# A change to a kernel

A Trainium2 kernel in raw Bass. Each change is traced through the code before it is run; then its result is given, and at the end why.

## The inputs

The reference program's inputs, by name, type and shape:

~~~text
L0_attn_x: float32 [4, 2048, 512]
L0_attn_W_kv_down: float32 [512, 128]
L0_attn_W_k_up: float32 [128, 512]
L0_attn_W_v_up: float32 [128, 512]
L0_attn_W_q: float32 [512, 512]
L0_attn_W_q_rope: float32 [512, 32]
L0_attn_W_k_rope: float32 [128, 32]
L0_attn_W_o: float32 [512, 512]
L0_ffn_W_r: float32 [512, 512]
L0_ffn_W_k: float32 [512, 512]
L0_ffn_W_v: float32 [512, 512]
L0_ffn_mu_r: float32 [512]
L0_ffn_mu_k: float32 [512]
L0_c: float32 [4, 512]
L0_wmod: float32 [512, 3072]
~~~

## The kernel

This version passes the check below. Parts that the changes do not touch are left out, as marked.

~~~python
from contextlib import ExitStack
import concourse.bass as bass
from concourse import mybir
F32 = mybir.dt.float32
F32R = mybir.dt.float32r
ALU = mybir.AluOpType
ACT = mybir.ActivationFunctionType
AX_X = mybir.AxisListType.X
P = 128
NB, T, D = 4, 2048, 512
NH, HD, DR = 16, 32, 32
DC = 128
CH = 512
NCH = NB * T // CH
TCH = T // CH
NC = D // P
TB = CH // P
GH = P // HD
NG = NH // GH
NU = NG * NB
# ... lines 21 to 27 left out
def waits(eng, *pairs):
    pairs = [(sem, v if isinstance(v, int) else eng.snap(v)) for sem, v in pairs]
    for sem, v in pairs:
        eng.wait_ge(sem, v)
def wait_alone(eng, sem, value, mark):
    eng.wait_ge(sem, value)
    eng.sem_inc(mark, 1)
def three_pass(mm, out, stat, mov, first=True, last=True):
    mm(out, stat[0], mov[0], start=first, stop=False)
# ... lines 37 to 58 left out
    sb = lambda n, s, d: ctx.enter_context(nc.sbuf_tensor("prj_" + n, s, d))
# ... lines 60 to 71 left out
        sb = lambda n, s: ctx.enter_context(nc.sbuf_tensor("mod_" + n, s, F32))
        return sb("wmod", [P, 6, NC, D]), sb("xn", [P, TB, D]), sb("rows", [NB, 4, D]), gates
def modulation_buffers(nc, ctx, under_operands):
# ... lines 75 to 77 left out
    for n in ("c_t", "e_t", "s_t"):
        mod[n] = ctx.enter_context(nc.sbuf_tensor("mod_" + n, [P, NC, NB], F32))
    for n in ("c_in", "e_done", "v_chain", "s_ready", "col_ready", "row_ready", "rows_ready", "mod_done",
              "gate_ready", "gate_stored", "fill", "filled", "w_hi", "w_lo"):
        mod[n] = ctx.enter_context(nc.semaphore("mod_" + n))
    mod["w_in"] = [ctx.enter_context(nc.semaphore(f"mod_w_in{part}")) for part in range(6)]
    return mod
def projection(nc, keep, dram, scratch, prj, ops):
    with ExitStack() as ctx:
        sb = lambda n, s, d: ctx.enter_context(nc.sbuf_tensor("prj_" + n, s, d))
        sem = lambda n: ctx.enter_context(nc.semaphore("prj_" + n))
# ... lines 89 to 106 left out
        bn_done, mv_done, veps_done, rstd_done = sem("bn_done"), sem("mv_done"), sem("veps_done"), sem("rstd_done")
        xn_ready, t_ready, hf_ready = sem("xn_ready"), sem("t_ready"), sem("hf_ready")
        hhi_ready, hlo_ready = sem("hhi_ready"), sem("hlo_ready")
        grp_ready, hi_ready = sem("grp_ready"), sem("hi_ready")
        rot_mul, rot_sum, rot_hi, rot_lo = sem("rot_mul"), sem("rot_sum"), sem("rot_hi"), sem("rot_lo")
        taken = [sem(f"taken{s}") for s in range(4)]
# ... lines 113 to 118 left out
        UPTO = {g: 2 * i + 2 for i, g in enumerate(("q1", "k0", "q2", "k1", "q3", "k2"))}
        UPTO["k3"] = len(DIAGONAL)
        UPTO.update({f"v{m}": len(DIAGONAL) + 1 + 4 * (m + 1) for m in range(TB)})
        FROM = dict(zip(UPTO, [0, *UPTO.values()]))
# ... lines 123 to 127 left out
        gate_ready, gate_stored, fill, filled = (mod[n] for n in ("gate_ready", "gate_stored", "fill", "filled"))
# ... lines 129 to 135 left out
        IDX = {g: i for i, g in enumerate(GRP)}
        USES = [len(range(s, NGRP, 4)) for s in range(4)]
        HI = {g: i + 1 for i, g in enumerate(g for g in GRP if g not in ("qr", "kr") and g[0] != "v")}
# ... lines 139 to 146 left out
        sp_mark, dve_mark = sem("sp_mark"), sem("dve_mark")
# ... lines 148 to 208 left out
        def _(dve):
# ... lines 210 to 222 left out
            def gated_linear():
                dve.wait_ge(e_done, 1)
                link(dve.tensor_scalar(e_t[:], e_t[:], 1.0, None, ALU.add))
# ... lines 226 to 230 left out
            def take_columns(two):
                dve.wait_ge(col_ready, two[-1] + 1)
                for i in two:
                    for b in range(NB):
                        counted(dve.tensor_scalar(keep["mod"][:, i, :, b * TCH:(b + 1) * TCH],
                                                  col_bank(i)[:, :, b:b + 1].broadcast_to([P, NC, TCH]), float(i % 2), None, ALU.add))
# ... lines 237 to 244 left out
            def gates():
                link(dve.scalar_tensor_tensor(out=gabs, in0=graw, scalar=-1.0, in1=graw, op0=ALU.mult, op1=ALU.max))
                link(dve.tensor_scalar(graw, graw, 0.0, 2.0, ALU.is_ge, ALU.mult))
                link(dve.tensor_scalar(graw, graw, -1.0, None, ALU.add))
# ... lines 249 to 254 left out
            def layernorm(n):
# ... lines 256 to 262 left out
                dve.tensor_scalar(veps[:], mv[:, :, 1], EPS, None, ALU.add).then_inc(veps_done, 1)
# ... lines 264 to 270 left out
            def modulate(n, reuse):
                for c in range(NC):
# ... lines 273 to 275 left out
                    dve.tensor_scalar(h_f[:, c, :], ps_t[:, c, :], keep["mod"][:, 1, c, bass.ds(n, 1)],
                                      keep["mod"][:, 0, c, bass.ds(n, 1)], ALU.mult, ALU.add).then_inc(hf_ready, 1)
            def rotate(g, j, n, reuse):
# ... lines 279 to 290 left out
                dve.tensor_tensor(rot_f[:, j, :], rot_a[:, j, :], rot_b, ALU.add).then_inc(rot_sum, 1)
# ... lines 292 to 302 left out
            def maxima_ahead(g):
                for seq in range(FROM[g], UPTO[g]):
# ... lines 305 to 315 left out
                    dve.tensor_tensor_reduce(ps_t[:, seq % TB, 0:width], ps_t[:, seq % TB, 0:width], keep["mask_qk"][:, CH - width:CH],
                                             1.0, MASKED, ALU.add, ALU.max, top).then_inc(piece_taken, 1)
# ... lines 318 to 428 left out
        def _(pool):
# ... lines 430 to 446 left out
            pool.memset(keep["ident_f"][:], 0.0).then_inc(fill, 1)
            pool.memset(keep["mask_qk"][:], 0.0).then_inc(fill, 1)
            pool.wait_ge(fill, 2)
            pool.affine_select(out=keep["ident_f"][:], in_=keep["ident_f"][:], compare_op=ALU.not_equal, fill=1.0,
                               base=0, pattern=[[-1, P]], channel_multiplier=1).then_inc(filled, 1)
            pool.affine_select(out=keep["mask_qk"][:, CH - P:CH], in_=keep["mask_qk"][:, CH - P:CH], compare_op=ALU.is_ge, fill=MASKED,
                               base=0, pattern=[[-1, P]], channel_multiplier=1).then_inc(filled, 1)
# ... lines 454 to 459 left out
        def _(pe):
# ... lines 461 to 480 left out
            def over_channels(g, w, lo_col, width, n):
                pe.wait_ge(*bank_free(g, n))
                for c in range(NC):
                    if IDX[g] == 0:
                        pe.wait_ge(hlo_ready, NC * n + c + 1)
                    last = three_pass(mm, ps[0:width, IDX[g] % 4, :],
                                      [a[:, c, lo_col:lo_col + width] for a in w], [a[:, c, :] for a in h],
                                      first=(c == 0), last=(c == NC - 1))
# ... lines 489 to 509 left out
                       start=True, stop=True).then_inc(piece_ready, 1)
            def body(n, nxt):
                product_q = lambda g: over_channels(f"q{g}", w_q, g * P, P, n)
                product_k = lambda g: from_latent(f"k{g}", [a[:, 0, g * P:(g + 1) * P] for a in w_up], [a[:] for a in ckv], P, n)
                if n == 0:
                    pe.wait_ge(w_lo, 1)
                over_channels("c", w_down, 0, DC, n)
                if n == 0:
                    pe.wait_ge(w_lo, len(prj["weights"]))
                over_channels("qr", w_qr, 0, 2 * DR, n)
                product_q(0)
                pe.wait_ge(*was_taken("c", n))
                from_latent("kr", [a[:] for a in w_kr], [a[:] for a in ckv], 2 * DR, n)
                ahead = (lambda g: None) if nxt else maxima_ahead
                product_q(1)
                ahead("q1")
                product_k(0)
                ahead("k0")
                product_q(2)
                ahead("q2")
                product_k(1)
                ahead("k1")
                if nxt:
                    transposes(n + 1, True)
                product_q(3)
                ahead("q3")
                product_k(2)
                ahead("k2")
                product_k(3)
                ahead("k3")
                for m in range(TB):
                    from_latent(f"v{m}", [a[:, m * P:(m + 1) * P] for a in ckv], [a[:, 1, :] for a in w_up], P, n)
                    ahead(f"v{m}")
            pe.wait_ge(s_ready, 1)
            row_product(0)
            row_product(1)
            pe.wait_ge(filled, 2)
            transposes(0, False)
            columns((0, 1))
            row_product(3)
            pe.wait_ge(rows_ready, 1)
            row_product(4)
            pe.wait_ge(rows_ready, 2)
            row_product(2)
            pe.wait_ge(mod_done, 1)
            row_product(5)
            columns((2, 3))
            for n in range(0, NCH - 1):
                body(n, True)
            body(NCH - 1, False)
STEPS = [TB * (j + 1) for j in range(TCH)]
# ... lines 561 to 584 stand in the diff
        owners = owners_of(u, j)
        mine = [i for i, o in enumerate(owners) if o == "G"]
        if j == 0:
            made.append((j, "head"))
        for n, i in enumerate(mine):
            if n:
                made.append((j, i))
            read_by[j, i] = len(made) + (n == 0)
    return made, read_by
def max_pieces(j):
# ... lines 595 to 605 stand in the diff
    for s in due:
        j = max(j for j in range(TCH) if FIRST[j] <= s)
        own += GH * step_width(s) * (2 if SHARE_OF[j][s - FIRST[j]] == "T" else 1)
    return own / CH + GH * any(FIRST[j] == (2 * m) % NSTEP for j in range(TCH))
PIECE, CLOSING = 2.8, 19
def deal(items, pairs, late, early):
    closes = lambda m: CLOSING * any((FIRST[j] + STEPS[j] + 2 + CLOSE_LATER[j]) % NSTEP == 2 * m for j in range(TCH))
    share = lambda rho, m: max(0.0, (rho * streams(m) - closes(m)) / (PIECE - rho))
    low, high = 0.0, PIECE - 0.01
    for _ in range(60):
        rho = (low + high) / 2
        low, high = (rho, high) if sum(share(rho, m % (NSTEP // 2)) for m in pairs) < len(items) else (low, rho)
    out, seen = {}, 0.0
    for m in pairs:
        for half in (0, 1):
            done = round(seen)
            seen += share(high, m % (NSTEP // 2)) / 2
            some = items[done:round(seen)]
            for n, it in enumerate(some):
                at = (2 * m + half + (n + 0.5) / len(some) - 2 * pairs[0]) / (2 * len(pairs))
                out.setdefault(int(2 * pairs[0] + late + at * (2 * len(pairs) - late - early)), []).append(it)
    assert sum(map(len, out.values())) == len(items)
    return out
def maximum_plan():
    plan = {t: [] for t in range(NU * NSTEP + 1)}
    half = NSTEP // 2
    for u in range(NU):
        part = {(j, kc): [(u, *it) for it in max_pieces(j) if it[-1] == kc] for j in range(TCH) for kc in range(j + 1)}
        if u == 0:
            spans = [(part[1, 1], range(0, 1)), (part[2, 0] + part[2, 1] + part[2, 2], range(2, 5)),
                     (sum((part[3, kc] for kc in range(TCH)), []), range(5, 11))]
        else:
            order = ((0, 0), (1, 0), (2, 0), (1, 1), (2, 1), (2, 2), (3, 0), (3, 1), (3, 2), (3, 3))
            spans = [(sum((part[p] for p in order), []), range(half * u - half + 12, half * u + 11))]
        for items, pairs in spans:
            for t, some in deal(items, pairs, *((0.6, 1.0) if u else (0, 0))).items():
                plan[t] += some
    for t in range(NU * NSTEP - 1, -1, -1):
        for it in plan[t]:
            if it[2] != "turn" and it[1:] == max_pieces(it[1])[-1]:
                plan[t + 1].append((*it[:2], "turn"))
    return plan
def low_queries(u, j):
    return 1 if (u, j) == (NU - 1, TCH - 1) else (TCH * u + j) % QB_RING
def operands(nc, ctx):
    sb = lambda n, s, d: ctx.enter_context(nc.sbuf_tensor("att_" + n, s, d))
    sems = lambda n: [ctx.enter_context(nc.semaphore(f"att_{n}{j}")) for j in range(TCH)]
    maxima_held = {"piece_max": sb("piece_max", [P, TCH, GH * TB, TCH], F32), "row_max": sb("row_max", [P, TCH, GH * TB], F32),
                   "neg_max": sb("neg_max", [GH * TB, TCH, P], F32R)}
    return {"k_a": sb("k_a", [P, GH, T], F32R), "v": sb("v", [P, TCH, TB, P], F32),
            "q_a": [sb(f"q_a{j}", [P, GH, CH], F32R) for j in range(2)],
# ... lines 657 to 659 left out
            **{n: ctx.enter_context(nc.semaphore("att_" + n)) for n in ("piece_ready", "piece_taken", "max_ready")},
            **{n: ctx.enter_context(nc.semaphore("prj_" + n)) for n in ("st_q", "st_k", "st_v", "st_r")}}
def raw_views(nc):
    with ExitStack() as ctx:
        ctx.enter_context(nc.sbuf_tensor("under_raw", [P, TCH * (GH * TB * (TCH + 1) + P) + GH * T + TCH * TB * P], F32))
        names = ("w_o", "w_r", "w_v", "w_k", "att")
        return {n: ctx.enter_context(nc.sbuf_tensor("raw_" + n, [P, NC, D], F32)) for n in names}
def late_operands(nc, ctx, ops):
    sb = lambda n: ctx.enter_context(nc.sbuf_tensor("att_" + n, [P, GH, CH], F32R))
    ops["q_a"].append(sb("q_a2"))
    ops["k_next"] = sb("k_next")
    ops["w_in"] = [ctx.enter_context(nc.semaphore(f"ffn_w_in_{a}")) for a in "orkv"]
    ops["att_in"] = ctx.enter_context(nc.semaphore("ffn_att_in"))
    for name in ("w_turned", "w_hi", "w_lo", "wo_hi", "wo_lo", "att_hi", "att_lo", "o_stored"):
        ops[name] = ctx.enter_context(nc.semaphore("ffn_" + name))
def last_stage_views(nc):
    with ExitStack() as ctx:
        sb = lambda n, s, d: ctx.enter_context(nc.sbuf_tensor("ffn_" + n, s, d))
        sb("under_att", [P, 2 * GH * CH + GH * T], F32)
        att = sb("att_hi", [P, NG, CH], F32R), sb("att_lo", [P, NG, CH], F32R)
        return att, ctx.enter_context(nc.psum_tensor("ffn_ps_t2", [P, NC, CH], F32))
def output_weight(ops):
    return [ops["k_a"][:, part, :].rearrange("p (c n) -> p c n", c=NC) for part in (0, 1)]
def receptance_weight(ops):
    return [ops["k_a"][:, part, :].rearrange("p (c n) -> p c n", c=NC) for part in (2, 3)]
def operand_loads(sp, scratch, ops, k_b=None, kb_in=None):
    heads = {a: scratch[a].rearrange("n (h r) t -> n r h t", h=GH) for a in ("q_hi", "q_lo", "k_hi", "k_lo")}
    def rotary(a, i):
        return scratch[a][i % NCH][:, None, :].broadcast_to([DR, GH, CH])
    def load_q_a(u, j):
        i = TCH * u + j
        for row, src in ((0, heads["q_hi"][i]), (HD, rotary("qr_hi", i)),
                         (2 * HD, heads["q_hi"][i]), (3 * HD, rotary("qr_hi", i))):
            sp.dma_start(as_f32(ops["q_a"][j][row:row + HD, :, :]), src).then_inc(ops["q_in"][j], 16)
    def load_q_b(u, j):
        i = TCH * u + j
        for row, src in ((0, heads["q_lo"][i]), (HD, rotary("qr_lo", i))):
            sp.dma_start(as_f32(ops["q_b"][low_queries(u, j)][row:row + HD, :, :]), src).then_inc(ops["qb_in"][j], 16)
    def load_k_a(u, j):
        i = TCH * u + j
        for row, src in ((0, heads["k_hi"][i]), (HD, rotary("kr_hi", i)),
                         (2 * HD, heads["k_lo"][i]), (3 * HD, rotary("kr_lo", i))):
            sp.dma_start(as_f32(ops["k_a"][row:row + HD, :, j * CH:(j + 1) * CH]), src).then_inc(ops["k_in"][j], 16)
    def load_k_b(u, j):
        i = TCH * u + j
        for row, src in ((0, heads["k_hi"][i]), (HD, rotary("kr_hi", i))):
            sp.dma_start(as_f32(k_b[row:row + HD, :, j * CH:(j + 1) * CH]), src).then_inc(kb_in[j], 16)
    def load_v(u, j):
        sp.dma_start(ops["v"][:, j, :, :], scratch["v"][TCH * u + j]).then_inc(ops["v_in"][j], 16)
    return load_q_a, load_q_b, load_k_a, load_k_b, load_v, (heads, rotary)
def attention(nc, keep, scratch, ops, dram):
    with ExitStack() as ctx:
        sb = lambda n, s, d: ctx.enter_context(nc.sbuf_tensor("att_" + n, s, d))
        sem = lambda n: ctx.enter_context(nc.semaphore("att_" + n))
        k_a, v = ops["k_a"], ops["v"]
        k_b = sb("k_b", [2 * HD + 1, GH, T], F32R)
        ops["q_a"].append(sb("q_a3", [P, GH, CH], F32R))
        ops["q_b"] += [sb(f"q_b{j}", [2 * HD + 1, GH, CH], F32R) for j in range(1, QB_RING)]
        q_a, q_b = ops["q_a"], ops["q_b"]
        sums = [sb("sum_g0", [P, GH, CH], F32)]
        probs = [sb(f"probs{i}", [P, GH, CH], F32) for i in range(RING)]
        k_next = ops["k_next"]
# ... lines 722 to 727 stand in the diff
        ps_m = ctx.enter_context(nc.psum_tensor("att_ps_m", [P, MBANKS, CH], F32))
        q_in, k_in, qb_in, v_in = (ops[n] for n in ("q_in", "k_in", "qb_in", "v_in"))
        kb_in = [sem(f"kb_in{j}") for j in range(TCH)]
        m_in = ops["m_in"]
        st_q, st_k, st_v, st_r = (ops[n] for n in ("st_q", "st_k", "st_v", "st_r"))
        scores_ready = sem("scores_ready")
        probs_ready = sem("probs_ready")
        pv_done = sem("pv_done")
        sum_added = sem("sum_added")
        o_copied = sem("o_copied")
        closed = sem("closed")
        rden_ready = sem("rden_ready")
        kn_in = sem("kn_in")
        o_ready = sem("o_ready")
        o_stored = ops["o_stored"]
# ... lines 743 to 748 stand in the diff
        PLACE = {it: n for n, it in enumerate(ORDER)}
        LAST = [it for it in ORDER if it[1:] == max_pieces(it[1])[-1]]
        def from_next(item):
            u, j, *_, kc = item
            return u > 0 and j < TCH - 1 and kc == 0
        assert NSTEP % RING == 0
        MADE, READ_BY = sums_made()
        READ_LAST = sums_made(NU - 1)[1]
        def heads_ready(u, s, hh):
            return GH * (NSTEP * u + s) + hh + 1 + SBANKS
        def future_cleared(u, j, i):
            return TB * (TCH * u + j) + i - TB * j + 1
        def summed(u, j, i):
            return len(MADE) * (u + 1) + (READ_LAST if u == NU - 1 else READ_BY)[j, i]
        def denominators_ready(u, j):
            if CLOSES_FIRST[j]:
                return pv_done, NSTEP * u + FIRST[j] + STEPS[j] + RING
            return closed, TCH * u + j + 2
        STEP_OF = [(u, j, i) for u in range(NU) for j in range(TCH) for i in range(STEPS[j])]
        TAKE_AT = {NSTEP * u + FIRST[j] + STEPS[j] - 1 + LAG: (u, j) for u in range(NU) for j in range(TCH)}
        CLOSE_AT = {min(t + CLOSE_LATER[j], NU * NSTEP + LAG - 1): (u, j) for t, (u, j) in TAKE_AT.items()}
        def owner(t):
            u, j, i = STEP_OF[t]
            return owners_of(u, j)[i]
        def turned(u, j):
            return PLACE[(u, j, "turn")] + 1
        sp_mark, pool_mark = sem("sp_mark"), sem("pool_mark")
        block = ctx.enter_context(nc.Block())
        @block.sync
        def _(sp):
            load_q_a, load_q_b, load_k_a, load_k_b, load_v, (heads, rotary) = operand_loads(sp, scratch, ops, k_b, kb_in)
            def load_k_next(u):
                i = TCH * u
                for row, src in ((0, heads["k_hi"][i]), (HD, rotary("kr_hi", i)),
                                 (2 * HD, heads["k_lo"][i]), (3 * HD, rotary("kr_lo", i))):
                    sp.dma_start(as_f32(k_next[row:row + HD, :, :]), src).then_inc(kn_in, 16)
            def place_max(u, j):
                wait_alone(sp, piece_taken, turned(u, j), sp_mark)
                sp.dma_start(as_f32(q_b[low_queries(u, j)][2 * HD:2 * HD + 1, :, :]).rearrange("o h (r t) -> o (h r) t", t=P),
                             as_f32(neg_max[:, j, :])).then_inc(m_in[j], 16)
            def store_o(u, j):
                wait_alone(sp, o_ready, TCH * u + j + 2, sp_mark)
                sp.dma_start(scratch["o"][TCH * u + j], o_sb[j % 2][:]).then_inc(o_stored, 16)
            def load_weight(i):
                name = ("w_o", "w_r", "w_k", "w_v")[i]
                sp.dma_start(ops["raw"][name][:], dram[name].rearrange("(c p) n -> p c n", p=P)).then_inc(ops["w_in"][i], 16)
            def load_for_last_stage(j):
                wait_alone(sp, scores_ready, GH * (NSTEP * (NU - 1) + FIRST[j] + STEPS[j]), sp_mark)
                if j == 0:
                    wait_alone(sp, o_stored, 16 * (TCH * (NU - 2)), sp_mark)
# ... lines 799 to 803 left out
            def body(u, nxt):
                if u:
                    store_o(u - 1, TCH - 1)
                if nxt:
                    load_k_next(u + 1)
                    wait_alone(sp, scores_ready, GH * (NSTEP * u + STEPS[0]), sp_mark)
# ... lines 810 to 815 left out
                if nxt:
                    wait_alone(sp, scores_ready, GH * (NSTEP * u + FIRST[1] + STEPS[1]), sp_mark)
                    load_q_a(u + 1, 1)
                    load_q_b(u + 1, 0)
                else:
                    wait_alone(sp, scores_ready, GH * (NSTEP * u + FIRST[1] + STEPS[1]), sp_mark)
# ... lines 822 to 825 left out
                if nxt:
                    wait_alone(sp, scores_ready, GH * (NSTEP * u + FIRST[2] + STEPS[2]), sp_mark)
# ... lines 828 to 832 left out
                if nxt:
                    for c in range(TCH - 1):
                        wait_alone(sp, scores_ready, GH * (NSTEP * u + FIRST[TCH - 1] + TB * (c + 1)), sp_mark)
                        load_k_a(u + 1, c)
                        load_k_b(u + 1, c)
                        wait_alone(sp, pv_done, NSTEP * u + FIRST[TCH - 1] + TB * (c + 1) + RING, sp_mark)
# ... lines 839 to 847 left out
                    wait_alone(sp, pv_done, NSTEP * (u + 1) + RING, sp_mark)
# ... lines 849 to 865 left out
        def _(act):
            act.sem_inc(probs_ready, SBANKS)
# ... lines 868 to 872 left out
            def exponentials(t):
                u, j, i = STEP_OF[t]
# ... lines 875 to 877 left out
                for hh in range(GH):
                    act.wait_ge(scores_ready, GH * t + hh + 1)
                    if hh == 0 and t >= RING:
                        act.wait_ge(pv_done, t + 1)
                        if owner(t - RING) != "T":
                            act.wait_ge(sum_added, summed(*STEP_OF[t - RING]))
                    act.activation(probs[t % RING][:, hh, c0:CH], ps_s[(GH * t + hh) % SBANKS][:, c0:CH], ACT.Exp,
                                   scale=SCALE).then_inc(probs_ready, 1)
            def take_output(u, j):
                act.wait_ge(pv_done, NSTEP * u + FIRST[j] + STEPS[j] + RING)
                if u == 0 and j == 0:
                    act.wait_ge(st_r, 64 * NCH + 1)
                if TCH * u + j >= 2:
                    act.wait_ge(o_stored, 16 * (TCH * u + j - 1))
                act.copy(o_sb[j % 2][:], ps_o[:]).then_inc(o_copied, 1)
            def split_first():
                act.wait_ge(ops["w_in"][0], 16)
                for g in range(NC):
                    act.copy(output_weight(ops)[0][:, g, :], ops["raw"]["w_o"][:, g, :]).then_inc(ops["wo_hi"], 1)
                act.wait_ge(ops["att_in"], 16)
                for g in range(NG):
                    act.copy(ops["att"][0][:, g, :], ops["raw"]["att"][:, g, :]).then_inc(ops["att_hi"], 1)
            for t in range(NU * NSTEP + LAG):
                if t < NU * NSTEP:
                    exponentials(t)
                if t == STEPS[0] - 1:
                    place_first_max(1)
                if t == NU * NSTEP:
                    split_first()
                if t in TAKE_AT:
                    take_output(*TAKE_AT[t])
            act.wait_ge(ops["w_turned"], NC)
            act.copy(receptance_weight(ops)[0], ops["ps_t"][:]).then_inc(ops["w_hi"], 1)
        @block.vector
        def _(dve):
            dve.sem_inc(o_ready, 1)
            dve.sem_inc(rden_ready, TB)
            def maxima(items):
                for item in items:
                    j, seq, bank = item[1], PLACE[item], PLACE[item] % MBANKS
                    dve.wait_ge(piece_ready, seq + 1)
                    if item[2] == "turn":
                        dve.tensor_scalar(neg_max[:, j, :], ps_m[0:GH * TB, bank, 0:P], -1.0, None,
                                          ALU.mult).then_inc(piece_taken, 1)
                        continue
                    _, _, hh, r, kc = item
                    top = piece_max[:, j, hh * TB + r, kc:kc + 1]
                    if kc < j:
                        dve.tensor_reduce(top, ps_m[:, bank, :], AX_X, ALU.max).then_inc(piece_taken, 1)
                    else:
                        width = (r + 1) * P
                        dve.tensor_tensor_reduce(ps_m[:, bank, 0:width], ps_m[:, bank, 0:width], keep["mask_qk"][:, CH - width:CH],
                                                 1.0, MASKED, ALU.add, ALU.max, top).then_inc(piece_taken, 1)
                    if item in LAST:
                        dve.wait_ge(piece_taken, seq + 1)
                        dve.tensor_reduce(row_max[:, j, :], piece_max[:, j, :, 0:j + 1], AX_X, ALU.max).then_inc(max_ready, 1)
            def invert(u, j, r):
                if r == 0:
                    dve.wait_ge(*denominators_ready(u, j))
                cols = ps_d[:, r * P:(r + 1) * P]
                dve.reciprocal(cols, cols).then_inc(rden_ready, 1)
# ... lines 939 to 945 stand in the diff
                extras[t + 2].append(lambda u=u, j=j: normalise(u, j))
            def output_weight_low(c):
                high, low = output_weight(ops)
                dve.wait_ge(ops["wo_hi"], c + 1)
                dve.tensor_tensor(low[:, c, :], ops["raw"]["w_o"][:, c, :], as_f32(high[:, c, :]),
                                  ALU.subtract).then_inc(ops["wo_lo"], 1)
            for t, extra in extras.items():
                if t == NU * NSTEP + LAG:
                    for c in range(NC):
                        output_weight_low(c)
                items = PLAN.get(t, [])
                for n in range(len(extra) + 1):
                    maxima(items[len(items) * n // (len(extra) + 1):len(items) * (n + 1) // (len(extra) + 1)])
                    if n < len(extra):
                        extra[n]()
        @block.gpsimd
        def _(pool):
            pool.sem_inc(sum_added, len(MADE))
            pool.sem_inc(closed, 1)
            pool.memset(as_f32(k_b[2 * HD:2 * HD + 1, :, 0:CH]), 1.0).then_inc(ones_ready, 1)
            pool.memset(as_f32(k_b[2 * HD:2 * HD + 1, :, CH:T]), 1.0).then_inc(ones_ready, 1)
# ... lines 967 to 976 stand in the diff
                c0 = CH - step_width(s)
                new = probs[s % RING][:, :, c0:CH]
                if i >= TB * j:
                    pool.wait_ge(cleared, future_cleared(u, j, i))
                else:
                    pool.wait_ge(probs_ready, heads_ready(u, s, GH - 1))
                if i == mine[1]:
                    first = probs[(FIRST[j] + mine[0]) % RING]
                    pool.wait_ge(closed, max(1, TCH * u + j))
                    if c0:
                        pool.tensor_copy(sum_g[:, :, 0:c0], first[:, :, 0:c0]).then_inc(sum_added, 1)
                    pool.tensor_tensor(sum_g[:, :, c0:CH], first[:, :, c0:CH], new, ALU.add).then_inc(sum_added, 1)
                else:
                    pool.wait_ge(sum_added, summed(u, j, i) - 1)
                    pool.tensor_tensor(sum_g[:, :, c0:CH], sum_g[:, :, c0:CH], new, ALU.add).then_inc(sum_added, 1)
# ... lines 992 to 1003 stand in the diff
            for g in range(NG):
                pool.wait_ge(ops["att_hi"], g + 1)
                pool.tensor_tensor(ops["att"][1][:, g, :], ops["raw"]["att"][:, g, :], as_f32(ops["att"][0][:, g, :]),
                                   ALU.subtract).then_inc(ops["att_lo"], 1)
        @block.tensor
        def _(pe):
            mm = pe.matmul
            pe.sem_inc(pv_done, RING)
            def loads(u):
                return 4 * 16 * (u + 1)
            def maximum(item):
                place = PLACE[item]
                bank = place % MBANKS
                u, j = item[:2]
                if place >= MBANKS:
                    pe.wait_ge(piece_taken, place - MBANKS + 1)
                if item[2] == "turn":
                    pe.wait_ge(max_ready, LAST.index((u, *max_pieces(j)[-1])) + 1)
                    pe.transpose(ps_m[0:GH * TB, bank, 0:P], row_max[:, j, :], keep["ident_f"][:]).then_inc(piece_ready, 1)
                    return
                _, _, hh, r, kc = item
                if hh == 0 and r == 0:
                    if kc == 0:
                        pe.wait_ge(q_in[j], loads(u))
                    if from_next(item):
                        pe.wait_ge(kn_in, 4 * 16 * u)
                    else:
                        pe.wait_ge(k_in[kc], loads(u))
                width = CH if kc < j else (r + 1) * P
                keys = k_next[:, hh, 0:width] if from_next(item) else k_a[:, hh, kc * CH:kc * CH + width]
                mm(ps_m[:, bank, 0:width], q_a[j][:, hh, r * P:(r + 1) * P], keys, start=True, stop=True).then_inc(piece_ready, 1)
            def scores(u, j, i, hh):
                s = FIRST[j] + i
                at = GH * (NSTEP * u + s) + hh
                bank = at % SBANKS
                c0 = max(0, i - TB * j) * P
                need = [(probs_ready, at + 1)]
                if i == 0 and hh == 0:
                    need += [(qb_in[j], 2 * 16 * (u + 1)), (m_in[j], 16 * u + 16)]
                if u == 0 and j == 1 and i == 0 and hh == 0:
                    need += [(ones_ready, 2)]
                if i == TB * j and hh == 0:
                    need += [(k_in[j], loads(u)), (kb_in[j], 2 * 16 * (u + 1))]
                waits(pe, *need)
                out = ps_s[bank]
                mm(out[:, c0:CH], k_a[:, hh, i * P:(i + 1) * P], q_a[j][:, hh, c0:CH], start=True, stop=False)
                last = mm(out[:, c0:CH], k_b[:, hh, i * P:(i + 1) * P], q_b[low_queries(u, j)][0:2 * HD + 1, hh, c0:CH], start=False, stop=True)
                last.then_inc(scores_ready, 1)
            def over_keys(out, stat, mov, start, stop, c0=0):
                for hh in range(GH):
                    last = mm(out[hh * HD:(hh + 1) * HD, c0:CH], stat(hh), mov[:, hh, c0:CH],
                              start=start, stop=stop, skip_group_check=True)
                return last
            ones = lambda hh: keep["ones32"][:]
            def weighted_values(u, j, i):
                s = FIRST[j] + i
                c0 = max(0, i - TB * j) * P
                if i >= TB * j:
                    pe.wait_ge(cleared, future_cleared(u, j, i))
                else:
                    pe.wait_ge(probs_ready, heads_ready(u, s, GH - 1))
                if i == 0:
                    pe.wait_ge(o_copied, TCH * u + j + 1)
                if i == TB * j:
                    pe.wait_ge(v_in[j], 16 * u + 16)
# ... lines 1069 to 1081 stand in the diff
                last = over_keys(ps_d, ones, sums[j % 2], start=opens, stop=not CLOSES_FIRST[j])
                last.then_inc(closed, 1)
            def over_two_steps(t, closing):
                if closing and CLOSES_FIRST[closing[1]]:
                    close_denominators(*closing)
                for due in (t - LAG - 1, t - LAG):
                    weighted_values(*STEP_OF[due])
                if closing and not CLOSES_FIRST[closing[1]]:
                    close_denominators(*closing)
            pe.wait_ge(ones_ready, 1)
            for t in range(NU * NSTEP + LAG):
                parts = [lambda hh=hh: scores(*STEP_OF[t], hh) for hh in range(GH) if t < NU * NSTEP]
                closing = CLOSE_AT.get(t)
                if t > LAG and t % 2 == 1:
                    parts.append(lambda: over_two_steps(t, closing))
                items = PLAN.get(t, [])
                for n, part in enumerate(parts):
                    part()
                    for it in items[len(items) * n // len(parts):len(items) * (n + 1) // len(parts)]:
                        maximum(it)
            pe.wait_ge(ops["w_in"][1], 16)
            pe.wait_ge(probs_ready, heads_ready(NU - 1, NSTEP - 1, GH - 1))
            for c in range(NC):
                if c == NC - 1:
                    pe.wait_ge(o_copied, TCH * NU + 1)
                for m in range(NC):
                    last = pe.transpose(ops["ps_t"][:, c, m * P:(m + 1) * P], ops["raw"]["w_r"][:, m, c * P:(c + 1) * P],
                                        keep["ident_f"][:])
                last.then_inc(ops["w_turned"], 1)
def feedforward(nc, keep, dram, scratch, out, ops):
    with ExitStack() as ctx:
        sb = lambda n, s, d: ctx.enter_context(nc.sbuf_tensor("ffn_" + n, s, d))
        sem = lambda n: ctx.enter_context(nc.semaphore("ffn_" + n))
        pair = lambda n, s: (sb(n + "_hi", s, F32R), sb(n + "_lo", s, F32R))
        w_o, w_r = output_weight(ops), receptance_weight(ops)
        w_k = ops["k_next"], sb("w_k_lo", [P, NC, D], F32R)
        w_v = pair("w_v", [P, NC, D])
        gate = sb("gate", [P, NB, 2, D], F32)
        att_f = sb("att_f", [P, NG, CH], F32)
        sb("att_room", [P, 2 * NG, CH], F32)
        att = ops["att"]
        x_sb = ops["v"].rearrange("p a b c -> p (a b c)").rearrange("p (m d) -> p m d", m=TB)
        x1 = sb("x1", [P, TB, D], F32)
        x1_kept = sb("x1_kept", [P, TB, D], F32)
        diff = sb("diff", [P, NC, CH], F32)
        mix_r, mix_k = (ops["q_a"][0], ops["q_a"][1]), (ops["q_a"][2], ops["q_b"][0])
        gate_r = sb("gate_r", [P, TB, D], F32)
        relu = sb("relu", [P, 2, CH], F32)
        act_f = sb("act_f", [P, 2, CH], F32)
        h2 = sb("h2", [P, NC, 1 + CH], F32)
        mu = sb("mu", [P, 2, NC], F32)
# ... lines 1133 to 1136 left out
        ctx.enter_context(nc.psum_tensor("ffn_ps_t_room", [P, NC, CH], F32))
# ... lines 1138 to 1145 left out
        mu_in, gate_in, gate_rest = sem("mu_in"), sem("gate_in"), sem("gate_rest")
        x_in, y_stored = sem("x_in"), sem("y_stored")
        att_hi, att_lo = ops["att_hi"], ops["att_lo"]
        grp_ready = sem("grp_ready")
        taken = [sem(f"taken{s}") for s in range(4)]
        x1_ready, x1_copied = sem("x1_ready"), sem("x1_copied")
        bn_done, mv_done, veps_done, rstd_done = sem("bn_done"), sem("mv_done"), sem("veps_done"), sem("rstd_done")
        xn_ready, t_ready, h2_ready, carry_ready = sem("xn_ready"), sem("t_ready"), sem("h2_ready"), sem("carry_ready")
        diff_ready = sem("diff_ready")
        mix_ready, mix_hi, mix_lo = ([sem(f"{a}_{g}") for g in "rk"] for a in ("mix_ready", "mix_hi", "mix_lo"))
        gate_ready, actf_ready, act_hi, act_lo = (sem(n) for n in ("gate_ready", "actf_ready", "act_hi", "act_lo"))
        y_ready = sem("y_ready")
        GRP = [f"{a}{i}" for a in "rokv" for i in range(4)]
        IDX = {g: i for i, g in enumerate(GRP)}
# ... lines 1160 to 1171 left out
        dve_mark, pool_mark, sp_mark = sem("dve_mark"), sem("pool_mark"), sem("sp_mark")
        block = ctx.enter_context(nc.Block())
        @block.sync
        def _(sp):
# ... lines 1176 to 1178 left out
            def load_gate(b):
                sp.dma_start(gate[:, b:b + 1, :, :], scratch["gate"][None, b:b + 1].broadcast_to([P, 1, 2, D])).then_inc(gate_rest if b else gate_in, 16)
# ... lines 1181 to 1204 left out
        def _(dve):
# ... lines 1206 to 1219 left out
            def layernorm(n):
# ... lines 1221 to 1227 left out
                dve.tensor_scalar(veps[:], mv[:, :, 1], EPS, None, ALU.add).then_inc(veps_done, 1)
# ... lines 1229 to 1245 left out
            def mix(n, c, j):
# ... lines 1247 to 1250 left out
                dve.scalar_tensor_tensor(out=ps_t[:, 2 * j + c % 2, :], in0=diff[:, c, :], scalar=mu[:, j, c:c + 1],
                                         in1=h2[:, c, 0:CH], op0=ALU.mult, op1=ALU.add).then_inc(mix_ready[j], 1)
# ... lines 1253 to 1374 left out
        def _(pool):
# ... lines 1376 to 1379 left out
            def residual(n):
                for m in range(TB):
                    pool.wait_ge(x_in, 16 * n + 16)
                    pool.wait_ge(*o_taken(m, n))
                    pool.tensor_tensor(x1[:, m, :], x1[:, m, :], x_sb[:, m, :], ALU.add).then_inc(x1_ready, 1)
# ... lines 1385 to 1387 left out
            def body(n, nxt, after):
                b = n // TCH
                for m in range(TB):
                    wait_alone(pool, *was_taken(f"r{m}", n), pool_mark)
# ... lines 1392 to 1399 left out
                for m in range(TB):
                    pool.wait_ge(*was_taken(f"v{m}", n))
                    pool.wait_ge(x1_copied, TB * n + m + 2)
                    pool.tensor_tensor(x1_kept[:, m, :], x1_kept[:, m, :], gated[m], ALU.add).then_inc(y_ready, 1)
# ... lines 1404 to 1415 left out
        def _(pe):
            mm = pe.matmul
            def token_rows(g, act_pair, w, m, n, low_ready):
                pe.wait_ge(*bank_free(g, n))
                for c in range(NC):
                    if m == 0:
                        pe.wait_ge(low_ready, NC * n + c + 1)
                    last = three_pass(mm, ps[:, m, :], [a[:, c, m * P:(m + 1) * P] for a in act_pair],
                                      [a[:, c, :] for a in w], first=(c == 0), last=(c == NC - 1))
                last.then_inc(grp_ready, 1)
            def attention_out(n, reuse, part=range(TB)):
# ... lines 1427 to 1429 left out
                for m in part:
                    if reuse:
                        pe.wait_ge(*bank_free(f"o{m}", n - 1))
                    for c in range(NG):
                        last = three_pass(mm, ps[:, m, :], [a[:, c, m * P:(m + 1) * P] for a in att],
                                          [a[:, c, :] for a in w_o], first=(c == 0), last=(c == NG - 1))
# ... lines 1436 to 1444 left out
            def keys(m, n):
                pe.wait_ge(*bank_free(f"k{m}", n))
                for c in range(NC):
                    last = three_pass(mm, ps[:, m, :], [a[:, c, m * P:(m + 1) * P] for a in w_k],
                                      [a[:, c, :] for a in mix_k], first=(c == 0), last=(c == NC - 1))
# ... lines 1450 to 1479 left out
def rope_table():
    import numpy as np
    inv_freq = (np.float32(1.0) / np.float32(10000.0) ** (np.arange(0, DR, 2, dtype=np.float32) / np.float32(DR))).astype(np.float32)
    angle = np.outer(np.arange(T, dtype=np.float32), inv_freq).astype(np.float32).T
# ... lines 1484 to 1487 left out
def adaln_block(nc, dram, out):
# ... lines 1489 to 1496 left out
    with ExitStack() as ctx:
        sb = lambda n, s, d: ctx.enter_context(nc.sbuf_tensor(n, s, d))
# ... lines 1499 to 1507 left out
        with ExitStack() as held:
# ... lines 1509 to 1511 left out
            with ExitStack() as first:
                prj = projection_buffers(nc, first)
# ... lines 1514 to 1525 left out
def kernel(**inputs):
# ... lines 1527 to 1539 left out
    out = nc.dram_tensor("out_dram", (NB, T, D), _mybir.dt.float32, kind="ExternalOutput").ap()
# ... lines 1541 to 1543 left out
~~~

## The check

Each version is built for the chip and then run in the instruction-level simulator with its race detector on. The run must end, and the outputs must be finite and agree with the reference within bounds. A version can fail by a data race, a semaphore race, a deadlock, NaN or inf, wrong values, a read of memory that it has not written, or a refusal by the build. The simulator fills memory that was never written with NaN and refuses most reads of bytes that still belong to an earlier tile.

## Change 1, to the kernel above

~~~diff
--- before.py
+++ after.py
@@ -561,24 +561,23 @@
 FIRST = [sum(STEPS[:j]) for j in range(TCH)]
 NSTEP = sum(STEPS)
 RING = 5
+LARGEST = 3.0e38
 QB_RING = 3
 SBANKS = 3
 MBANKS = 3
 LAG = 2
-SHARE_OF = ("GGGG", "GGGGGGGG", "GGGGGGGGTGGT", "GGGGGGTGGGGGGGGG")
-CLEAR_AHEAD = (((0, 0), (1, 1), (2, 2), (3, 3)),
-               ((4, 4), (5, 4), (6, 5), (7, 5)),
-               ((8, 7), (9, 7), (10, 8), (11, 8)),
-               ((12, 12), (13, 13), (14, 14), (15, 14)))
+SHARE_OF = ("GGGG", "GGGGGGGG", "GGGGGGGGGGGT", "GGGGGGGGGGGGGGGG")
 SHARE_LAST = "GGTGGTGGTGGGTTTT"
 CLOSE_LATER = (0, 2, 2, 2)
 CLOSES_FIRST = [owners[-1] == "T" and not later for owners, later in zip(SHARE_OF, CLOSE_LATER)]
-OPENED_BY_SUM = ["T" not in (owners.rstrip("T") if first else owners) for owners, first in zip(SHARE_OF, CLOSES_FIRST)]
 def step_width(s):
     j = max(j for j in range(TCH) if FIRST[j] <= s)
     return CH - max(0, s - FIRST[j] - TB * j) * P
 def owners_of(u, j):
     return SHARE_LAST if (u, j) == (NU - 1, TCH - 1) else SHARE_OF[j]
+def opened_by_sum(u, j):
+    owners = owners_of(u, j)
+    return "T" not in (owners.rstrip("T") if CLOSES_FIRST[j] else owners)
 def sums_made(u=0):
     made, read_by = [], {}
     for j in range(TCH):
@@ -595,11 +594,6 @@
     return [(j, hh, r, kc) for kc in range(j + 1) for hh in range(GH) for r in range(TB)]
 def pieces_ahead():
     return max_pieces(0) + [(0, "turn")] + [it for it in max_pieces(1) if it[-1] == 0]
-def pool_order(j):
-    order = [("add", i) for i in range(STEPS[j])]
-    for i, ahead_of in CLEAR_AHEAD[j]:
-        order.insert(order.index(("add", ahead_of)), ("clear", i))
-    return order
 def streams(m):
     own = sum(2 * GH * step_width(s) for s in (2 * m, 2 * m + 1))
     due = [(2 * m - 2) % NSTEP, (2 * m - 1) % NSTEP]
@@ -722,6 +716,7 @@
         sums += [sb("sum_g1", [P, GH, CH], F32)]
         piece_max, row_max, neg_max = (ops[n] for n in ("piece_max", "row_max", "neg_max"))
         o_sb = [sb(n, [P, CH], F32) for n in ("o_sb0", "o_sb1")]
+        past_only = sb("past_only", [P, P], F32)
         ps_s = [ctx.enter_context(nc.psum_tensor(f"att_ps_s{i}", [P, CH], F32)) for i in range(SBANKS)]
         ps_o = ctx.enter_context(nc.psum_tensor("att_ps_o", [P, CH], F32))
         ps_d = ctx.enter_context(nc.psum_tensor("att_ps_d", [P, CH], F32))
@@ -743,6 +738,7 @@
         piece_ready, piece_taken, max_ready = (ops[n] for n in ("piece_ready", "piece_taken", "max_ready"))
         ones_ready = sem("ones_ready")
         cleared = sem("cleared")
+        table_ready = sem("table_ready")
         AHEAD = [(0, *it) for it in pieces_ahead()]
         PLAN = maximum_plan()
         ORDER = AHEAD + [it for t in sorted(PLAN) for it in PLAN[t]]
@@ -939,7 +935,16 @@
             def normalise(u, j):
                 waits(dve, (rden_ready, TB * (TCH * u + j + 2)), (o_copied, TCH * u + j + 2))
                 dve.tensor_tensor(o_sb[j % 2][:], o_sb[j % 2][:], ps_d[:], ALU.mult).then_inc(o_ready, 1)
+            def clear_future(u, j, i):
+                if (u, j, i) == (0, 0, 0):
+                    dve.wait_ge(table_ready, 2)
+                dve.wait_ge(probs_ready, heads_ready(u, FIRST[j] + i, GH - 1))
+                at = probs[(FIRST[j] + i) % RING][:, :, (i - TB * j) * P:(i - TB * j + 1) * P]
+                dve.tensor_tensor(at, at, past_only[:, None, :].broadcast_to([P, GH, P]), ALU.min).then_inc(cleared, 1)
             extras = {t: [] for t in range(NU * NSTEP + LAG + 2)}
+            for t, (u, j, i) in enumerate(STEP_OF):
+                if i >= TB * j:
+                    extras[t + 1].append(lambda u=u, j=j, i=i: clear_future(u, j, i))
             for t, (u, j) in CLOSE_AT.items():
                 for r in range(TB):
                     extras[t + 1 + r // 2].append(lambda u=u, j=j, r=r: invert(u, j, r))
@@ -967,10 +972,10 @@
             pool.wait_ge(ones_ready, 2)
             pool.wait_ge(st_v, 16 * NCH + 1)
             pool.wait_ge(st_r, 64 * NCH + 1)
-            def clear_future(u, j, i):
-                at = probs[(FIRST[j] + i) % RING][:, :, (i - TB * j) * P:(i - TB * j + 1) * P]
-                pool.affine_select(out=at, in_=at, compare_op=ALU.is_ge, fill=0.0, base=0, pattern=[[0, GH], [1, P]],
-                                   channel_multiplier=-1).then_inc(cleared, 1)
+            pool.memset(past_only[:], LARGEST).then_inc(table_ready, 1)
+            pool.wait_ge(table_ready, 1)
+            pool.affine_select(out=past_only[:], in_=past_only[:], compare_op=ALU.is_ge, fill=0.0, base=0, pattern=[[1, P]],
+                               channel_multiplier=-1).then_inc(table_ready, 1)
             def add(u, j, i, mine):
                 s = FIRST[j] + i
                 sum_g = sums[j % 2]
@@ -992,12 +997,8 @@
             def body(u):
                 for j in range(TCH):
                     mine = [n for n, o in enumerate(owners_of(u, j)) if o == "G"]
-                    for what, i in pool_order(j):
-                        if what == "clear" and i >= TB * j:
-                            wait_alone(pool, probs_ready, heads_ready(u, FIRST[j] + i, GH - 1), pool_mark)
-                            clear_future(u, j, i)
-                        if what == "add" and i in mine[1:]:
-                            add(u, j, i, mine)
+                    for i in mine[1:]:
+                        add(u, j, i, mine)
             for u in range(NU):
                 body(u)
             pool.wait_ge(closed, TCH * (NU - 1) + TCH)
@@ -1069,13 +1070,13 @@
                 last = over_keys(ps_o, lambda hh: v[:, i // TB, i % TB, hh * HD:(hh + 1) * HD], probs[s % RING],
                                  start=(i == 0), stop=(i == STEPS[j] - 1), c0=c0)
                 if owners_of(u, j)[i] == "T":
-                    first = not OPENED_BY_SUM[j] and i == owners_of(u, j).index("T")
+                    first = not opened_by_sum(u, j) and i == owners_of(u, j).index("T")
                     if first:
                         pe.wait_ge(o_ready, TCH * u + j + 1)
                     last = over_keys(ps_d, ones, probs[s % RING], start=first, stop=(CLOSES_FIRST[j] and i == STEPS[j] - 1), c0=c0)
                 last.then_inc(pv_done, 1)
             def close_denominators(u, j):
-                opens = OPENED_BY_SUM[j]
+                opens = opened_by_sum(u, j)
                 if opens:
                     pe.wait_ge(o_ready, TCH * u + j + 1)
                 pe.wait_ge(sum_added, summed(u, j, owners_of(u, j).rindex("G")))
~~~

### Trace

1. The hunks, in order.
 - Constants: `LARGEST` is added, `CLEAR_AHEAD` is dropped, and `SHARE_OF` moves more steps to G. `OPENED_BY_SUM[j]` becomes `opened_by_sum(u, j)`.
 - `pool_order` is removed.
 - SBUF `past_only` [P, P] F32 and semaphore `table_ready` are added.
 - DVE gains `clear_future` (ALU.min on `probs`, increments `cleared`), placed in `extras[t + 1]`.
 - Pool builds the table and loses its own `clear_future`.
 - Pool `body` runs only the adds, so the `wait_alone(pool, probs_ready, ...)` goes.
 - PE takes `start` for `ps_d` from the new function.

2. The table. Pool issues `memset(past_only, LARGEST)` (`table_ready` 1), waits for 1, then issues `affine_select` (`table_ready` 2). The pattern keeps an element where column − partition >= 0, which is query >= key, and fills 0 elsewhere. That is the old condition. A kept probability gives min(x, 3e38) = x. A future one gives min(x, 0) = 0. 3.0e38 lies below the fp32 maximum. The first clear waits `table_ready` 2, which only both increments reach, and later clears follow it on DVE.

3. Space, in bytes. k_a 32768, v 8192, maxima 4·(4·80 + 4·128 words) = 3328, four q_a 32768, k_next 8192, k_b 32768, three q_b 24576, sums 16384, probs 40960, o_sb 4096: 204032. Kept tensors that show a size: mask 2048, ident 512, ones32 128; with mod 1536 as a guess this gives 208256. `past_only` adds 512: 208768 with that guess, against about 208 KiB. Any further kept tensors stand in left-out lines. The sum fits as far as it can be formed.

4. Could Pool's memset of `past_only` hit projection data still being stored? It follows `pool.wait_ge(st_v, 16 * NCH + 1)` and `st_r`. The tensor comes right after `o_sb`, whose first write waits `st_r`. The projection layout is left out; no printed line shows an overlap with another store.

5. The clear operand. `probs[(FIRST[j] + i) % RING][:, :, (i - TB * j) * P: ...]` is [P, 4, 128], with a broadcast of `past_only` of the same shape. Both are F32, in SBUF, starting at partition 0, and min is legal on VectorE. For i = 8, j = 2 the columns are 0:128; for i = 11 they are 384:512, equal to c0:CH, which the exponential wrote.

6. Counts on `cleared`. One engine increments in STEP_OF order, one step per slot. (0,0,0) expects 1, (0,0,3) expects 4, (0,1,4) expects 4+0+1 = 5, (1,0,0) expects 17. The order matches `future_cleared`.

7. Who reads uncleared data? The PE waits `cleared` when i >= TB*j, and Pool's `add` does the same. For j = 0 the first add (i = 1) also reads step 0; it waits for 2, which implies step 0 is cleared. For j >= 1, steps 0 and 1 are not diagonal, and `heads_ready` of the later one covers both. For reuse, exp(t) waits `pv_done` t+1, and the PE took `cleared` before that product, so the clear precedes the overwrite. A G step also waits `sum_added`. Removing Pool's wait exposes nothing.

8. Sum counts. j = 0: head 1, then i = 1, 2, 3 give counts 2, 3, 4, and `read_by[0,0]` is 2. Later groups add len(mine) − 1. `MADE` and `READ_LAST` both come from `owners_of`, so `summed` follows the new shares. The two `sums` buffers are guarded by `closed` >= TCH*u+j: group 2 waits 2, the close of group 0.

9. Deadlock through DVE order? DVE slot t holds the clear of step t−1, which needs exp(t−1). That needs scores(t−1) from PE slot t−1, `pv_done` of step t−6 and its sum. At odd t the PE reads steps t−3 and t−2, cleared in slots t−2 and t−1. Example t = 3: steps 0 and 1, slots 1 and 2. No edge points forward.

10. The unit boundary. Group j = 3 closes at 24+16−1+2+2 = 43, with normalise in DVE slot 45. Group 0 of the next unit closes in PE slot 45 and waits `o_ready`. Slot 45 has three extras (two inverts and normalise; step 44 is not diagonal), so DVE takes 3/4 of the items first, while the PE has issued 4/5. The clears of steps 40 to 43 sit in slots 41 to 44 and need scores the PE has already issued. ACT's `take_output` at 41 follows exp(40) and exp(41), so it does not block clear(40). Clear(42) follows it, but `take_output` needs the PE no further than slot 41, whose products rest on clears up to slot 40.

11. The piece plan shifts because `streams` uses `SHARE_OF`: the pairs whose due steps include 20 or 30 lose 4. The estimate for rho is about 0.9, about 11 pieces in a full pair. Item 48 (key chunk 1) falls near slot 34, after its load at scores of step 31. The turn of j = 1 falls near 39, before scores(44). Spans, order and the 0.6/1.0 margins stand, so the last turn is at 63 or earlier, before 64.

12. Denominators. All `CLOSES_FIRST` are False. For j = 3, u < NU−1: no T, so the close starts `ps_d` over the full width. For (NU−1, 3): first T at i = 2, c0 = 0; it waits on the j = 2 normalise (DVE slot 29, PE slot 29), and the last unit has no pieces there. The function returns False there, so the close does not start again.

13. j = 2 now has its first T at i = 11, so `start=True` covers only columns 384:512. Does the close, `start=False` over all 512 columns, add to the old reciprocals in 0:384? The Trainium skill's PSUM page states that the first matmul clears the written-bits of the whole 2 KiB bank in the quadrants it writes. Each head writes its own 32-partition quadrant with start set, so all four are cleared. The close then overwrites 0:384 and adds in 384:512. Step 11 contributes nothing to earlier columns, so the sum is right. The start waits `o_ready`, so the previous normalise (slot 17) has finished, against PE slot 25.

14. Forecast. The riskiest new accesses are the partial-width start on `ps_d`, closed by the bank-wide clearing of bits, and the DVE clear in the ring, closed by the `cleared` and `pv_done` waits. No fault is found; what remains is the left-out projection layout and the tightness of SBUF. A pass is expected.

Verdict before the run: it passes the check (chance of passing: 80 in 100).

### Result

The version passed the check. It also gave the right result on a Trainium2 chip.

## Why change 1 passed

A near version failed with a data race:

~~~text
RaceCondition: Single-core race (core 0)
WRITE(att_past_only) without proper synchronization with prior op READ(prj_rot_lo) that updates prj_st_r to 1009, but this WRITE only waited on prj_st_r >= 961. The prior op is SDMA packets on HWDGE queue of SP (qSPDynamicHW) engines 0,1,2,3,4,5,6,7,8,9,10,11,12,13,14,15 (#222 on engine 0).
Prior Instruction I-799 :  SP DMACopy out=[dt.float32@s_qr_lo_set+245760:[[512, 32], [1, 512]]] in=[dt.float32@prj_rot_lo_set:[[1024, 32], [1, 512]]] queue=qSPDynamicHW mode=Copy oob_is_err=True cce_op=AluOpType.bypass single_packet=False ant_dge_precooked=True  update:S[prj_st_r]+=16
[cut]
~~~

From that version to this one:

~~~diff
--- before.py
+++ after.py
@@ -971,10 +971,10 @@
             pool.memset(as_f32(k_b[2 * HD:2 * HD + 1, :, CH:T]), 1.0).then_inc(ones_ready, 1)
             pool.wait_ge(ones_ready, 2)
+            pool.wait_ge(st_v, 16 * NCH + 1)
+            pool.wait_ge(st_r, 64 * NCH + 1)
             pool.memset(past_only[:], LARGEST).then_inc(table_ready, 1)
             pool.wait_ge(table_ready, 1)
             pool.affine_select(out=past_only[:], in_=past_only[:], compare_op=ALU.is_ge, fill=0.0, base=0, pattern=[[1, P]],
                                channel_multiplier=-1).then_inc(table_ready, 1)
-            pool.wait_ge(st_v, 16 * NCH + 1)
-            pool.wait_ge(st_r, 64 * NCH + 1)
             def add(u, j, i, mine):
                 s = FIRST[j] + i
~~~

The easiest place to break is the first write of `past_only`. The new tensor reuses SBUF that the projection stage stored from. The near version's message shows it: WRITE(att_past_only) against READ(prj_rot_lo), an SP DMA to `s_qr_lo_set` that raises `prj_st_r` to 1009, while the write was ordered only behind 961. The write is likely Pool's `pool.memset(past_only[:], LARGEST)`, the first write of that name; the printed part does not name its instruction.

The two versions differ only in where the two waits stand. Here `pool.wait_ge(st_r, 64 * NCH + 1)` precedes the memset. With `NCH` 16 that is 1025, which covers 1009; 961 is 64 * 15 + 1. In the near version the same wait came after both table writes and ordered nothing for them.

The rule comes from code and message: a write over bytes that a DMA still reads must be ordered behind that DMA, as by a wait for its full semaphore count. The Trainium skill's DMA page agrees that only the full increment means a DMA is done. Whether the `st_v` wait is needed too is not run.

The other delicate place is the partial-width `start` on `ps_d` for group 2. Each head starts its own 32-partition quadrant, which clears that quadrant's written-bits over the whole bank, so the close overwrites columns 0:384.

The trace in hindsight. Step 4 decided it: it asked whether the table write could hit projection data still being stored and quoted the `st_v` and `st_r` waits before it. The projection layout was left out, so the overlap stayed open there; the near run confirms an overlap with `prj_rot_lo`. Step 14 ranked the `ps_d` start and the DVE clear as riskier.

Two rested on guesses: "mod 1536" in step 3 has no printed shape, and the slot estimates of step 11 ("near slot 34", "near 39") were not computed through `deal`.

The result settles for this build the space doubt of step 3, the slot order of steps 9 to 11 and the partial start of step 13. The chip run gave the right result too.

To carry over. When a change adds a buffer to a stage that reuses an earlier stage's SBUF, find its first write and check that waits for that earlier stage's stores from the same bytes stand before it, on the same engine or handed on to it, with the count of the last such store and not an earlier one.
